# A change to a kernel

A Trainium2 kernel in raw Bass. Each change is traced through the code before it is run; then its result is given, and at the end why.

## The inputs

The reference program's inputs, by name, type and shape:

~~~text
L0_attn_x: float32 [1, 4096, 256]
L0_attn_w_in_local: float32 [768, 256]
L0_attn_b_in_local: float32 [768]
L0_attn_w_out_local: float32 [256, 256]
L0_attn_b_out_local: float32 [256]
L0_attn_w_in_global: float32 [768, 256]
L0_attn_b_in_global: float32 [768]
L0_attn_w_out_global: float32 [256, 256]
L0_attn_b_out_global: float32 [256]
L0_ffn_gate_weight: float32 [32, 256]
L0_ffn_e_score_correction_bias: float32 [32]
L0_ffn_experts_gate_up: float32 [32, 256, 256]
L0_ffn_experts_down: float32 [32, 256, 128]
L0_ffn_shared_gate_w: float32 [256, 256]
L0_ffn_shared_up_w: float32 [256, 256]
L0_ffn_shared_down_w: float32 [256, 256]
~~~

## The kernel

This version passes the check below. Parts that the changes do not touch are left out, as marked.

~~~python
from contextlib import ExitStack
import numpy as np
import concourse.bass as bass
from concourse import mybir
F32 = mybir.dt.float32
I32 = mybir.dt.int32
U32 = mybir.dt.uint32
ALU = mybir.AluOpType
ACT = mybir.ActivationFunctionType
X_AXIS = mybir.AxisListType.X
P = 128
D = 256
KC = D // P
T = 4096
NT = T // P
E = 32
I = 128
SI = 256
TOPK = 6
# ... lines 20 to 23 left out
HALF = 0.5
SEG = 64
NSEG = T // SEG
HL, HDL = 8, 32
HG, HDG = 4, 64
EPS = 1e-5
ROW = D + 2 * E
# ... lines 31 to 37 stand in the diff
    if isinstance(value, int) and value <= 0:
        return
    eng.wait_ge(sem, value)
def by_pairs(eng, n, body):
    body(0, 0)
    body(1, 1)
    with eng.Fori(1, n // 2) as pair:
        body(pair * 2, 0)
        body(pair * 2 + 1, 1)
# ... lines 47 to 60 left out
class Steps:
    def __init__(self, eng, sem):
        self.eng, self.sem, self.base, self.n = eng, sem, 0, 0
    def rebase(self, base):
        self.base, self.n = base, 0
    def did(self, ins):
        ins.then_inc(self.sem, 1)
        self.n += 1
    def sync(self):
        self.eng.wait_ge(self.sem, self.base + self.n)
    def then(self, ins):
        self.did(ins)
        self.sync()
def build(nc, x_in, gate_t, gate_bias, wgu_in, wdn_in, wsg_in, wsu_in, wsd_in,
          wi_l, bi_l, wo_l, bo_l, wi_g, bi_g, wo_g, bo_g, out):
    ctx = ExitStack()
    with ctx:
        def sb(name, shape, dt=F32):
            return ctx.enter_context(nc.sbuf_tensor(name, shape, dt))
        def sem(name):
            return ctx.enter_context(nc.semaphore(name))
        rows_dram = nc.dram_tensor("dispatch_rows", [E * CAP, ROW], F32).ap()
        answers_dram = nc.dram_tensor("answers", [T * TOPK, D], F32).ap()
        xnt_dram = nc.dram_tensor("normed_transposed", [NT, P, D], F32).ap()
        wgu = sb("wgu", [P, KC, E * 2 * I])
        wdn = sb("wdn", [P, E * D])
# ... lines 87 to 97 left out
        ident = sb("ident", [P, P])
        ones = sb("ones", [P, P])
        before = sb("before", [P, P])
# ... lines 101 to 103 left out
        iota_e = sb("iota_e", [P, E])
        iota_cap = sb("iota_cap", [P, E])
        iota_thr = sb("iota_thr", [P, E])
        iota_blk = sb("iota_blk", [P, 2])
# ... lines 108 to 127 left out
        mrep = sb("mrep", [P, 2, E + 8 - TOPK])
        slotm = sb("slotm", [P, 2, E])
        nth = sb("nth", [P, 2, E])
        sel = sb("sel", [P, 3, E])
        cw = sb("cw", [P, 2, E])
        csum = sb("csum", [P, 3, 2])
# ... lines 134 to 141 stand in the diff
        rows = blk
        xbt = sb("xbt", [P, 2, D])
        sg = sb("sg", [P, 2, I])
        hb = sb("hb", [P, 2, I])
# ... lines 146 to 171 left out
        diag_twice = flat[:, E * E:E * E + 2 * P].rearrange("p (h b) -> p h b", h=2)
        skip = flat[:, E * E + 2 * P:E * E + 4 * P]
        more_rows = flat[:, E * E + 4 * P:E * E + 4 * P + 4 * ROW].rearrange("p (q r) -> p q r", q=4)
        more_answers = flat[:, 0:4 * D].rearrange("p (q d) -> p q d", q=4)
        def block_rows(q):
            return blk[:, q, :] if q < 4 else more_rows[:, q - 4, :]
        def block_answers(q):
# ... lines 179 to 184 stand in the diff
            v = flat[:, at[0]:at[0] + n]
            at[0] += n
            if len(shape) == 2:
# ... lines 188 to 190 left out
        kt = sb("kt", [P, 2, 2 * P])[:]
        qt = [t[:].rearrange("p j s -> p (j s)").rearrange("p (m n) -> p m n", m=2) for t in (hsh, ssg)]
        ssub = share(HL, SEG)
# ... lines 194 to 209 left out
        vv = sb("vv", [P, 2, D])
# ... lines 211 to 213 left out
        prob = sb("prob", [P, HL, SEG])
# ... lines 215 to 223 left out
        ps = ctx.enter_context(nc.psum_tensor("ps", [P, 8, 512], F32))
# ... lines 225 to 230 left out
        consts = sem("consts")
        vstep = sem("vector_step")
        vpassed = sem("vector_passed")
# ... lines 234 to 239 stand in the diff
                self.xn = s("rt_xn")
                self.xt = s("rt_xt")
                self.xts = s("rt_xts")
                self.store = [s("rt_store0"), s("rt_store1")]
                self.lg = s("rt_lg")
                self.ex = s("rt_ex")
                self.sel = s("rt_sel")
                self.rk = s("rt_rk")
# ... lines 248 to 254 stand in the diff
                    self.sh_sg = s("sh_sg")
                    self.sh_h = s("sh_h")
                    self.sh_d = s("sh_d")
# ... lines 258 to 263 stand in the diff
                s = lambda name: sem(f"{name}_{n}")
                self.cnt = s("tb_diag")
# ... lines 266 to 272 stand in the diff
                self.staged = s("ex_staged")
                self.gu = s("ex_gu")
                self.sg = s("ex_sg")
# ... lines 276 to 282 stand in the diff
                s = lambda name: sem(f"{name}_{n}")
                self.ans = [[s(f"cb_ans{part}_{j}") for j in range(2)] for part in range(2)]
                self.early = s("cb_early")
                self.xs = [s(f"cb_xs{q}") for q in range(2)]
                self.gu = s("cb_gu")
# ... lines 288 to 303 left out
        X = [ExpertSems(n) for n in range(2)]
# ... lines 305 to 359 left out
        def load_experts(sp, p):
# ... lines 361 to 363 left out
            for k in range(2):
                sp.dma_start(rows_dram[bass.ds(p * (2 * CAP) + k * CAP, P), :], padt[:]).then_inc(padded, 16)
            sp.dma_start(wdn[:, bass.ds(p * (2 * D), 2 * D)], wdn_in[:, bass.ds(p * (2 * D), 2 * D)]
                         ).then_inc(ld_exp, 16)
            for c in range(KC):
                part = bass.ds(p * (4 * I), 4 * I)
                sp.dma_start(wgu[:, c, part], wgu_in[c][:, part]).then_inc(ld_exp, 16)
        def sp_route(sp, s, more=None):
# ... lines 372 to 382 left out
            with sp.Fori(1, NT // 2) as p:
                pair(p)
        def sp_experts(sp, r, s):
            sp.wait_ge(s.tab, 1)
            for q in range(4):
# ... lines 388 to 404 stand in the diff
                sp.wait_ge(x.scat[q], 16 * (NB // ANSWERS))
            for i in range(NT):
                j = i % 3
# ... lines 408 to 421 left out
        def sp_combine(sp, x, s):
# ... lines 423 to 434 left out
            for q in range(ANSWERS):
                sp.wait_ge(x.scat[q], 16 * (NB // ANSWERS))
            for i in range(NT):
                load_answers(i)
                p = i // 2
                if i == 1:
                    sp.wait_ge(x.tx, NB)
                    sp.wait_ge(x.pick, 2 * NB)
                    load_pair(8)
                    load_pair(9)
                elif i % 2 and 9 <= p + 1 < NT // 2 - 2:
                    sp.wait_ge(s.gu, p + 1)
# ... lines 447 to 452 left out
        def make_consts(pool):
# ... lines 454 to 464 left out
            pool.affine_select(out=before[:], in_=ones[:], compare_op=ALU.is_gt, fill=0.0, base=0,
                               pattern=[[1, P]], channel_multiplier=-1).then_inc(consts, 1)
            for g in range(2):
                st.then(pool.memset(share_of[g * SEG:(g + 1) * SEG, g:g + 1], 1.0 / SEG))
            pool.sem_inc(consts, 1)
            def iota(dst, pattern, first, mul):
                pool.iota(dst, pattern=pattern, base=first, channel_multiplier=mul,
# ... lines 472 to 478 stand in the diff
        N_CONST = 9
        def pool_route_fours(pool, s):
            def pair(p, q0):
                pool.wait_ge(s.slots, p + 1)
                pool.wait_ge(s.rx, p + 1)
                pool.sem_inc(s.take, 1)
                for m in range(2 * TOPK):
                    if m == 4 and pair_exists(p + 2) and not (isinstance(p, int) and p == 0):
                        pool.wait_ge(s.xn, p * 2 + 6)
                        pool.sem_inc(s.take, 1)
                    if m == 8 and pair_exists(p + 1):
                        pool.wait_ge(s.sel, p + 2)
                        pool.sem_inc(s.take, 1)
# ... lines 492 to 496 left out
        def pool_route_paced(pool, s):
            def step_of(i, k):
                return ((a_s, i + 1), (a_o, i), (a_qk, i + 3), (a_out, i), (a_v, i + 2), (a_pt, i + 1))[k]
            def pair(p, q0):
                pool.wait_ge(s.slots, p + 1)
                pool.wait_ge(s.rx, p + 1)
                pool.sem_inc(s.take, 1)
                for t in range(2):
                    i = p * 2 + (6 + t)
                    for k in range(TOPK):
                        if exists(i):
                            event, value = step_of(i, k)
                            if not isinstance(value, int) or value <= NT:
                                pool.wait_ge(event, value)
                                pool.sem_inc(s.take, 1)
# ... lines 512 to 520 left out
        def pool_experts(pool, s):
            with pool.Fori(0, NB // ANSWERS) as g:
                for q in range(ANSWERS):
                    pool.wait_ge(s.y, g * ANSWERS + (q + 1))
                    pool.sem_inc(s.take, 1)
# ... lines 526 to 529 left out
        def pool_sum(pool, s):
            for i in range(NT):
                two = sums_of[i % 3][1]
                pool.wait_ge(s.ans[1][i % 3], 16 * (i // 3 + 1))
                pool.tensor_tensor(two[:, 0:D], two[:, 0:D], two[:, D:], ALU.add).then_inc(s.pair, 1)
        def pool_combine(pool, s):
            def body(i, j):
                for k, sums in enumerate((two_sums[j][:, 0, :], two_sums[j][:, 1, :], third_sum[j])):
                    pool.wait_ge(s.red, i * 2 + (1 if k < 2 else 2))
                    if k:
                        pool.wait_ge(s.part, i * 3 + k)
                    pool.sem_inc(ppassed, 1)
                    pool.tensor_tensor(xtile(i), xtile(i), sums, ALU.add).then_inc(s.part, 1)
# ... lines 543 to 549 left out
        def mm(out_, lhs, rhs, start=True, stop=True):
            return nc.tensor.matmul(out_, lhs, rhs, start=start, stop=stop)
        def pe_route_t(pe, s, i, q, bank=RT):
# ... lines 553 to 588 left out
        def pe_route(pe, s):
# ... lines 590 to 600 left out
            def body(p, k):
                if isinstance(p, int) and p == 0:
                    pe_route_rk(pe, s, p, VO)
                    pe_shared_gu(pe, s, 1, 1)
                    transposed(1, 1 - k)
                    for t in range(2):
                        pe_shared_dn(pe, s, t, t)
                    gate_up(1)
                    pe.wait_ge(s.rkr, 1)
                    pe_route_rk(pe, s, 1, VO)
                    return
                transposed(p + 1, 1 - k)
                if not (isinstance(p, int) and p == 1):
                    pe.wait_ge(s.rkr, p)
                    pe_route_rk(pe, s, p, VO)
                for t in range(2):
                    pe_shared_dn(pe, s, p * 2 + t, t)
                gate_up(p + 1)
# ... lines 619 to 625 left out
        def pe_table(pe, s):
            pe.wait_ge(s.cnt, 1)
            for k in range(4):
                m = mm(ps[:, 0, k * P:(k + 1) * P], ones[:], diag[:, k, :])
            for h in range(2):
                m = mm(ps[:, 1, h * P:(h + 1) * P], ones[:], diag_twice[:, h, :])
            m.then_inc(s.bc, 1)
        TX, GU, DN = 0, 2, 6
# ... lines 634 to 642 stand in the diff
                b = q % LOADS
                pe.wait_ge(s.ld[b], loaded(s, n, b))
# ... lines 645 to 653 stand in the diff
                        for c in range(KC):
                            g = mm(ps[:, GU + q % 4, half * P:(half + 1) * P],
# ... lines 656 to 670 stand in the diff
        def pe_experts_run(pe, s):
# ... lines 672 to 681 stand in the diff
                if p < 8:
                    pe.wait_ge(s.early, 16 * len(FETCHED))
                elif p < NT // 2 - 1:
                    pe.wait_ge(s.xs[p % 2], 16 * ((p - 8) // 2 + 1))
                positive(pe, s.h, p - 1)
                for k in range(4):
                    for c in range(KC):
                        m = mm(ps[:, 2 * (p % 2) + k // 2, (k % 2) * 2 * P:(k % 2 + 1) * 2 * P].rearrange(
                            "p (i t) -> p i t", i=2), wsgu[:, c, k * P:(k + 1) * P],
                            pair_rows(p)[:, :, c * P:(c + 1) * P], start=(c == 0), stop=(c == KC - 1))
                m.then_inc(s.gu, 1)
            def down(i):
                pe.wait_ge(s.h, i // 2 + 1)
                positive(pe, s.sum, i - 3)
                for c in range(SI // P):
                    at_ = c * 2 * P + (i % 2) * P
# ... lines 698 to 706 left out
        def pe_sum(pe, s):
            def body(i, q):
                j = i % 3
                four = sums_of[j][0]
                pe.wait_ge(s.ans[0][j], 16 * (i // 3 + 1))
                positive(pe, s.sum, i - 3)
                for k in range(4):
                    m = mm(ps[:, q, 0:D], ident[:], four[:, k * D:(k + 1) * D], start=(k == 0), stop=(k == 3))
                m.then_inc(s.four, 1)
# ... lines 716 to 738 left out
            def last_means():
                pe.wait_ge(m_w, NT // 4)
                pe.wait_ge(a_xts, 4)
                mm(ps[:, EARLY, 0:NSEG], ones[:], minus_mean[:].rearrange("p n g -> p (n g)")).then_inc(g_p, 1)
# ... lines 743 to 803 left out
        def pe_qk(pe, n, half, done, k, bank=QK):
# ... lines 805 to 823 left out
        def pe_t2(pe, i, bank=T2, at_=AFTER_S):
# ... lines 825 to 830 left out
        def pe_out(pe, i):
            pe.wait_ge(a_ots, i + 1)
            positive(pe, a_x2, i)
            first = isinstance(i, int) and i < 2
# ... lines 835 to 844 left out
        def pe_mix(pe, i, j):
# ... lines 846 to 848 left out
            for g in range(2):
                for r in range(4):
                    for half, bank in enumerate((HD, VO)):
                        keys, at_ = slice(half * SEG, (half + 1) * SEG), g * P + r * HDL
# ... lines 853 to 855 left out
        def pe_attend(pe, i, j, k, between):
            def turn(place):
                if place in between:
                    between[place]()
# ... lines 860 to 901 left out
        def pe_pass_b(pe, s, last_means):
            def body(p, k):
                def first():
                    if pair_exists(p - 2):
                        pe.wait_ge(s.ex, p - 1)
                    pe_route_t(pe, s, p * 2 - 2, 2 * (1 - k))
                def ranks():
                    if pair_exists(p - 2):
                        pe.wait_ge(a_ex, min(p * 2 + 2, NT) if isinstance(p, int) else p * 2 + 2)
                        pe_route_rk(pe, s, p - 2, RK_ATTEND)
                def second():
                    pe_route_lg(pe, s, p * 2 - 2, 2 * (1 - k))
                    pe_route_t(pe, s, p * 2 - 1, 2 * (1 - k) + 1)
                def before_prob():
                    ranks()
                    if pair_exists(p - 1):
                        second()
                odd = {}
                odd["before prob"] = before_prob
                if pair_exists(p - 1):
                    odd["after v"] = first
                    odd["last"] = lambda: pe_route_lg(pe, s, p * 2 - 1, 2 * (1 - k) + 1)
                if pair_exists(p - 3):
                    pe.wait_ge(s.rkr, p - 2)
                if pair_exists(p):
                    even = {}
                    if isinstance(p, int) and p < 2:
                        even, more = beside[2 * p], beside[2 * p + 1]
                        odd = {place: (lambda a=odd.get(place), b=more.get(place): [f() for f in (a, b) if f])
                               for place in ("after scores", "after qk", "after v", "before prob", "last")}
                    pe_attend(pe, p * 2, 0, k, even)
                    pe_attend(pe, p * 2 + 1, 1, k, odd)
                else:
                    if p == NT // 2:
                        pe_mix(pe, NT - 1, 1)
                        pe_out(pe, NT - 1)
                    ranks()
                    if pair_exists(p - 1):
                        first()
                        second()
                        odd["last"]()
            beside = [{"after scores": lambda: pe_t2(pe, 3, EARLY, 0), "after qk": last_means,
                       "before prob": lambda: pe.wait_ge(g_v, 1)},
# ... lines 945 to 949 left out
        def act_route_xt(act, s, i, q, bank=RT):
            j = q % 2
            act.wait_ge(s.xt, i + 1)
# ... lines 953 to 956 left out
            act.copy(xnt[:, j, :], ps[:, bank, 0:D]).then_inc(s.xts, 1)
# ... lines 958 to 962 left out
        def act_route_rows(act, s, p, k):
# ... lines 964 to 966 left out
            act.copy(rows[:, 2 * k:2 * k + 2, 0:D], xn[:, 2 * k:2 * k + 2, :]).then_inc(s.rx, 1)
        def act_route(act, s):
# ... lines 969 to 978 left out
            def body(p, k):
                if isinstance(p, int) and p == 0:
                    act_route_rows(act, s, p, k)
                    shared(p)
                    transposed(p + 1, 1 - k)
                else:
                    shared(p)
                    transposed(p + 1, 1 - k)
                    act_route_rows(act, s, p, k)
# ... lines 988 to 990 left out
            pairs_by_two(act, body, NT // 2)
        def act_experts(act, s):
            def xt_copy(n, j):
                act.wait_ge(s.tx, n + 1)
                positive(act, s.gu, n - 1)
                act.copy(xbt[:, j, :], ps[:, TX + j, 0:D]).then_inc(s.xt, 1)
            expert = [act.alloc_register(f"staged_expert{j}_{s.n}") for j in range(2)]
            def stage(n, j):
# ... lines 999 to 1004 stand in the diff
                positive(act, s.h, n - 1)
# ... lines 1006 to 1013 stand in the diff
            for j in range(2):
                act.reg_load(expert[j], itab[0:1, j:j + 1])
            xt_copy(0, 0)
            stage(0, 0)
            xt_copy(1, 1)
            stage(1, 1)
# ... lines 1020 to 1030 stand in the diff
                positive(act, s.h, p - 1)
                act.activation(pair_ssg[p % 2], ps[:, 2 * (p % 2), :], ACT.Silu).then_inc(s.sg, 1)
        def act_exp_table(act, x):
            act.wait_ge(x.h, NB)
            act.activation(sg[:, 0, 0:1], ones[:, 0:1], ACT.Exp)
        def act_late(act):
            for t in range(2):
                act.copy(late[t][:].rearrange("s (g t) -> s g t", g=2),
                         ident[0:NSEG, 2 * t:2 * t + 2].unsqueeze(2).to_broadcast([NSEG, 2, SEG])
                         ).then_inc(late_s, 1)
        def act_seg_exp(act):
            act.wait_ge(g_v, 4)
            act.activation(seg_sub[0:NSEG, 0:HG, :], seg_sub[0:NSEG, HG:2 * HG, :], ACT.Exp,
                           scale=float(HDG) ** -0.5).then_inc(g_a, 1)
        def act_v(act, i, j):
            act.wait_ge(a_v, i + 1)
            positive(act, a_o, i - 1)
            act.copy(vv[:, j, :], ps[:, VO, V0:V0 + D]).then_inc(a_vs, 1)
        def act_qk(act, p, half, k, bank=QK):
            act.wait_ge(a_qk, p * 2 + 1 + half)
# ... lines 1051 to 1057 left out
        def act_heads(act, i):
            act.wait_ge(a_o, i + 1)
            positive(act, a_out, i)
            act.copy(ot.rearrange("p (c q) -> p c q", c=KC), ps[:, HD:VO + 1, 0:P]).then_inc(a_ots, 1)
# ... lines 1062 to 1064 left out
        def act_xt(act, i, n, bank=T2, at_=AFTER_S):
            act.wait_ge(a_xt, i + 1)
            positive(act, a_v, i - 3)
            act.copy(rows_t(n), ps[:, bank, at_:at_ + D]).then_inc(a_xts, 1)
        def act_prob(act, i):
            act.wait_ge(a_pt, i + 1)
            positive(act, a_o, i)
            act.copy(pt.rearrange("p (g r) q -> p g (r q)", g=2), ps[:, QK:QK + 2, 0:4 * SEG]).then_inc(a_pts, 1)
        def act_attend(act, i, p, j, k, between):
            def turn(place):
                if place in between:
                    between[place]()
# ... lines 1077 to 1082 left out
            for h in range(HL):
                r, c = h % 4, h // 4
                at_ = 2 * r + c
                a = act.activation(ssub[:, at_, :], ps[:, r, c * SEG:(c + 1) * SEG], ACT.Exp,
                                   bias=nmax[:, h:h + 1], scale=float(HDL) ** -0.5,
                                   accum_out=psum_[:, at_:at_ + 1])
# ... lines 1089 to 1098 left out
        def act_pass_b(act, s):
            def body(p, k):
                even, odd = {}, {}
                if isinstance(p, int) and p == 1:
                    even["first"] = lambda: act_seg_exp(act)
                if pair_exists(p - 2):
                    even["first"] = lambda: act_route_ex(act, s, p - 2)
                if pair_exists(p - 1):
                    odd["after v"] = lambda: act_route_xt(act, s, p * 2 - 2, 2 * (1 - k))
                def last():
                    if pair_exists(p - 1):
                        act_route_xt(act, s, p * 2 - 1, 2 * (1 - k) + 1)
                    if pair_exists(p - 2):
                        act_route_rows(act, s, p - 2, k)
                odd["last"] = last
                if pair_exists(p):
                    act_attend(act, p * 2, p, 0, k, even)
                    act_attend(act, p * 2 + 1, p, 1, k, odd)
                else:
                    act_route_ex(act, s, p - 2)
                    if p == NT // 2:
                        act_prob(act, NT - 1)
                        act_heads(act, NT - 1)
                        for t in range(2):
                            act_route_xt(act, s, p * 2 - 2 + t, 2 * (1 - k) + t)
                    act_route_rows(act, s, p - 2, k)
# ... lines 1125 to 1134 left out
        def inverse_root(st, var, y, a, b, steps=3):
# ... lines 1136 to 1152 left out
        def v_statistics(v, st, i, n, steps=3, at=0):
# ... lines 1154 to 1162 left out
            which = slice(at, at + n)
# ... lines 1164 to 1236 left out
        def v_pairs(v, st, body, last, steps, rest=2):
# ... lines 1238 to 1250 left out
        def v_route(v, st, s):
# ... lines 1252 to 1255 left out
            def hidden(p):
                for t in range(2):
                    v.wait_ge(s.sh_sg, p * 2 + t + 1)
                    positive(v, s.sh_d, p * 2 + t - 1)
                    v.tensor_tensor(hsh[:, t, :], ssg[:, t, :], ps[:, SHARED_GU + t, SI:2 * SI],
                                    ALU.mult).then_inc(s.sh_h, 1)
            def add_shared(p):
                for t in range(2):
                    v.wait_ge(s.sh_d, p * 2 + t + 1)
                    v.scalar_tensor_tensor(out=xtile(p * 2 + t), in0=ps[:, SHARED_DN + t, 0:D], scalar=HALF,
                                           in1=xtile(p * 2 + t), op0=ALU.mult, op1=ALU.add).then_inc(s.sh_x, 1)
            def body(p, k):
                if isinstance(p, int) and p == 0:
                    v_norm(v, s, 1, 1, 2)
                    v_route_groups(v, st, s, 0)
                    v_route_six(v, st, s, 0)
                    v_route_weights(v, st, s, 0, 0)
                    v_route_ranks(v, st, s, 0, VO)
                    v_route_slots(v, st, s, 0, 0)
                    hidden(0)
                    v.wait_ge(ld_x[1], 16)
                    statistics(2)
                    v_norm(v, s, 2, 0, 0)
                    v_route_groups(v, st, s, 1)
                    v_route_six(v, st, s, 1)
                    v_route_weights(v, st, s, 1, 1)
                    v_route_ranks(v, st, s, 1, VO)
                    v_route_slots(v, st, s, 1, 1)
                    add_shared(0)
                    return
                if isinstance(p, int) and p == 1:
                    hidden(1)
                    add_shared(1)
                    v.wait_ge(ld_x[2], 16)
                    return
                if pair_exists(p + 1):
                    v_norm(v, s, p + 1, 1 - k, 2 - 2 * k)
                v_route_groups(v, st, s, p)
                v_route_six(v, st, s, p)
                hidden(p)
                v_route_ranks(v, st, s, p, VO)
                v_route_weights(v, st, s, p, k)
                v_route_slots(v, st, s, p, k)
                add_shared(p)
                if k == 0:
                    statistics(p + 2)
            v.wait_ge(ld_x[0], 16)
            v_statistics(v, st, 0, 2)
            v_norm(v, s, 0, 0, 0)
# ... lines 1305 to 1345 stand in the diff
            start = st.base + st.n
            st.rebase(start)
            def pick(n, q):
                b = q % LOADS
                v.wait_ge(s.ld[b], loaded(s, n, b))
                positive(v, s.pick, n * 2)
                positive(v, s.y, n - 3)
                for k, (col, out_) in enumerate(((COL_W, wcol), (COL_DEST, dcol))):
                    v.scalar_tensor_tensor(
                        out=picked[:, k, :], in0=iota_e[:], scalar=etab[:, bass.ds(n, 1)],
                        in1=block_rows(b)[:, col:col + E], op0=ALU.is_equal, op1=ALU.mult,
                        accum_out=out_[:, q:q + 1]).then_inc(s.pick, 1)
            def step(n, q, m=None):
                j = q % 2
                if m is None or n < NB:
                    v.wait_ge(s.sg, n + 1)
                    positive(v, s.d, n - 1)
                    v.tensor_tensor(hb[:, j, :], ps[:, GU + q % 4, P:2 * P], sg[:, j, :], ALU.mult).then_inc(s.h, 1)
                if m is None or n >= 2:
                    at_, k = (q + 6) % 8, (q + 6) % 8 % ANSWERS
# ... lines 1366 to 1368 left out
                    st.did(v.tensor_tensor(didx[:, k:k + 1], dcol[:, at_:at_ + 1], skip[:, bass.ds(n - 2, 1)], ALU.add))
                    v.wait_ge(s.d, n - 1)
                    v.wait_ge(s.pick, n * 2 - 2)
                    v.tensor_scalar(block_answers(k), ps[:, DN + j, 0:D], wcol[:, at_:at_ + 1], None, ALU.mult).then_inc(s.y, 1)
                    st.sync()
                if m is None or n + 2 < NB:
                    pick(n + 2, (q + 2) % 8)
            pick(0, 0)
# ... lines 1377 to 1388 stand in the diff
                v.wait_ge(s.pair, i + 1)
                v.tensor_tensor(xtile(i), sums_of[i % 3][1][:, 0:D], xtile(i), ALU.add).then_inc(s.own, 1)
            def stats_of(i):
# ... lines 1392 to 1394 left out
                st.did(v.bn_stats(stats[:], xtile(i)))
# ... lines 1396 to 1399 left out
            def roots(g, turn):
# ... lines 1401 to 1405 left out
                else:
                    newton(st, rstd4[:], a, b, 1)
                    if turn == 3:
# ... lines 1409 to 1413 left out
                        v.scalar_tensor_tensor(out=minus_mean[:, four, :], in0=share_rstd[:, four, :], scalar=-1.0,
                                               in1=mv[:, four, 0:1].to_broadcast([P, 4, 2]),
                                               op0=ALU.mult, op1=ALU.mult).then_inc(m_w, 1)
            def final(i, q):
                v.wait_ge(s.own, i + 1)
                v.wait_ge(s.four, i + 1)
                v.tensor_tensor(xtile(i), ps[:, q, 0:D], xtile(i), ALU.add).then_inc(s.sum, 1)
            def body(g, q):
                i = g * 4 + q
                done, turn = (g - 1, q - 1) if q else (g - 2, 3)
                if exists(i):
                    if exists(i - 2):
                        stats_of(i - 2)
                    own(i)
                    if i in (12, 14):
                        v_xn2(v, (i - 12) // 2)
                    if exists(i - 2):
                        finish_stats((q + 2) % 4)
                    if exists(i - 1):
                        final(i - 1, (q + 3) % 4)
                elif i == NT:
                    v_xn2(v, 2)
                    stats_of(NT - 2)
                    finish_stats(2)
                if 0 <= done < NT // 4:
                    roots(done, turn)
                if i == NT:
                    final(NT - 1, 3)
                    v_xn2(v, 3)
                    stats_of(NT - 1)
                    finish_stats(3)
# ... lines 1445 to 1538 left out
        def v_attend(v, st, i, between):
            def turn(place):
                if place in between:
                    between[place]()
# ... lines 1543 to 1560 left out
        def v_pass_b(v, st, s, last_roots):
            def body(p, k):
                even, odd = {}, {}
# ... lines 1564 to 1619 left out
        def _(sp):
# ... lines 1621 to 1633 left out
        def _(pool):
# ... lines 1635 to 1642 left out
        def _(pe):
# ... lines 1644 to 1656 left out
        def _(act):
# ... lines 1658 to 1667 left out
        def _(v):
# ... lines 1669 to 1709 left out
~~~

## The check

Each version is built for the chip and then run in the instruction-level simulator with its race detector on. The run must end, and the outputs must be finite and agree with the reference within bounds. A version can fail by a data race, a semaphore race, a deadlock, NaN or inf, wrong values, a read of memory that it has not written, or a refusal by the build. The simulator fills memory that was never written with NaN and refuses most reads of bytes that still belong to an earlier tile.

## Change 1, to the kernel above

~~~diff
--- before.py
+++ after.py
@@ -31,7 +31,9 @@
 COL_W, COL_DEST = D, D + E
 CAP = P + T
 NOWHERE = 2 * T * TOPK
-NB = 224
+WHOLE = T * TOPK // P
+MIXED = E // 2
+NB = WHOLE + MIXED
 MAGIC = 0x5F3759DF
 FILLER, CHOSEN = -3.0e38, 3.0e38
 def positive(eng, sem, value):
@@ -134,8 +136,10 @@
         slot = sb("slot", [P, 2, E])
         base = sb("base", [P, E])
         idx = sb("idx", [P, 4, 8], I32)
-        tbl = sb("tbl", [P, 6, E])
-        tcol = sb("tcol", [P, 12])
+        tbl = sb("tbl", [P, 8, E])
+        tcol = sb("tcol", [P, 16])
+        lent = sb("lent", [P, E])
+        half_of = sb("half_of", [P, 3])
         etab = sb("etab", [P, 2 * P])
         itab = sb("itab", [1, 4 * P], I32)
         blk = sb("blk", [P, 4, ROW])
@@ -179,6 +183,10 @@
             return yb[:, q, :] if q < 4 else more_answers[:, q - 4, :]
         staged = flat[:, E * E + 4 * P:E * E + 4 * P + 2 * KC * 2 * I].rearrange(
             "p (j c i) -> p j c i", j=2, c=KC)
+        def turned_hidden(j):
+            return kt[:, j, 0:P]
+        def upper_down(k):
+            return vv[:, k, :] if k < 2 else prob[:].rearrange("p h k -> p (h k)")[:, (k - 2) * D:(k - 1) * D]
         at = [0]
         def share(*shape):
             n = int(np.prod(shape))
@@ -234,6 +242,7 @@
         ppassed = sem("pool_passed")
         pstep = sem("pool_step")
         block = ctx.enter_context(nc.Block())
+        taken = sem("pool_taken")
         class RouteSems:
             def __init__(self, n):
                 s = lambda name: sem(f"{name}_{n}")
@@ -248,7 +257,7 @@
                 self.rkr = s("rt_rkr")
                 self.rx = s("rt_rx")
                 self.slots = s("rt_slots")
-                self.take = s("rt_take")
+                self.take = taken
                 self.scat = [s(f"rt_scat{q}") for q in range(4)]
                 if n == 0:
                     self.sh_gu = s("sh_gu")
@@ -258,6 +267,7 @@
                     self.sh_x = s("sh_x")
         LOADS, ANSWERS = 4, 8
         row_loads = [sem(f"ex_ld{q}") for q in range(LOADS)]
+        down_loads = [sem(f"ex_dn{q}") for q in range(4)]
         class ExpertSems:
             def __init__(self, n):
                 self.n = n
@@ -266,7 +276,11 @@
                 self.bc = s("tb_bc")
                 self.tab = s("tb_tab")
                 self.ld = row_loads
-                self.loaded_by_now = n * 16 * (NB // LOADS)
+                self.loaded_by_now = n * 16 * (WHOLE + 2 * MIXED) // LOADS
+                self.dn = down_loads
+                self.downs_by_now = n * 16 * MIXED // 4
+                self.th = s("ex_th")
+                self.ht = s("ex_ht")
                 self.tx = s("ex_tx")
                 self.xt = s("ex_xt")
                 self.pick = s("ex_pick")
@@ -276,7 +290,7 @@
                 self.h = s("ex_h")
                 self.d = s("ex_d")
                 self.y = s("ex_y")
-                self.take = s("ex_take")
+                self.take = taken
                 self.scat = [s(f"ex_scat{q}") for q in range(ANSWERS)]
         class CombineSems:
             def __init__(self, n):
@@ -388,17 +402,54 @@
                 sp.wait_ge(r.scat[q], 16 * TOPK * (NT // 4))
             sp.wait_ge(padded, 16 * E)
             sp.wait_ge(ld_small, N_SMALL)
-            def body(g, peeled):
+            first = [sp.alloc_register(f"first{k}_{s.n}") for k in range(2)]
+            ahead = [sp.alloc_register(f"first_half{k}_{s.n}") for k in range(16)]
+            def fetch(reg, n):
+                sp.reg_load(reg, itab[0:1, bass.ds(n + 2 * P, 1)])
+            def row_of(reg):
+                return sp.snap(reg, min_val=0, max_val=E * CAP - P)
+            def freed(n):
+                positive(sp, s.tx, n - (LOADS - 1))
+                positive(sp, s.pick, n * 2 - (2 * LOADS - 2))
+            def load(n, q, m=None):
+                at_ = row_of(first[q % 2])
+                if m is None or n + 1 < WHOLE:
+                    fetch(first[1 - q % 2], n + 1)
+                freed(n)
+                sp.dma_start(block_rows(q), rows_dram[bass.ds(at_, P), :]).then_inc(s.ld[q], 16)
+            def load_mixed(m):
+                n = WHOLE + m
+                freed(n)
+                for k in range(2):
+                    reg = ahead[(2 * m + k) % 16]
+                    sp.dma_start(block_rows(n % LOADS)[k * SEG:(k + 1) * SEG, :],
+                                 rows_dram[bass.ds(row_of(reg), SEG), :]).then_inc(s.ld[n % LOADS], 16)
+                    if m + 8 < MIXED:
+                        fetch(reg, WHOLE + 2 * (m + 8) + k)
+            upper = sp.alloc_register(f"upper_{s.n}")
+            def load_down(m):
+                n = WHOLE + m
+                sp.reg_load(upper, itab[0:1, bass.ds(WHOLE + 2 * m + 1, 1)])
+                if m >= 4:
+                    sp.wait_ge(s.d, n - 3)
+                e = sp.snap(upper, min_val=0, max_val=E - 1)
+                sp.dma_start(upper_down(n % 4), wdn_in[:, bass.ds(e * D, D)]).then_inc(s.dn[n % 4], 16)
+            fetch(first[0], 0)
+            for n in range(LOADS):
+                load(n, n, m=0)
+            with sp.Fori(1, WHOLE // LOADS - 4) as g:
                 for q in range(LOADS):
-                    n = g * LOADS + q
-                    first = sp.value_load(itab[0:1, bass.ds(n + 2 * P, 1)], min_val=0, max_val=E * CAP - P)
-                    if not peeled:
-                        sp.wait_ge(s.tx, n - (LOADS - 1))
-                        sp.wait_ge(s.pick, n * 2 - (2 * LOADS - 2))
-                    sp.dma_start(block_rows(q), rows_dram[bass.ds(first, P), :]).then_inc(s.ld[q], 16)
-            body(0, True)
-            with sp.Fori(1, NB // LOADS) as g:
-                body(g, False)
+                    load(g * LOADS + q, q)
+            for k, n in enumerate(range(WHOLE - 4 * LOADS, WHOLE)):
+                load(n, n % LOADS, m=0)
+                fetch(ahead[k], WHOLE + k)
+            for m in range(4):
+                load_down(m)
+            for m in range(MIXED + 4):
+                if m < MIXED:
+                    load_mixed(m)
+                if m >= 8:
+                    load_down(m - 4)
         def sp_sum(sp, x, s):
             ans_v = answers_dram.rearrange("(n p k) d -> n p (k d)", p=P, k=TOPK)
             for q in range(ANSWERS):
@@ -472,7 +523,7 @@
                           allow_small_or_imprecise_dtypes=True).then_inc(consts, 1)
             iota(iota_e[:], [[1, E]], 0, 0)
             iota(iota_cap[:], [[CAP, E]], P, 0)
-            iota(iota_thr[:], [[P, E]], 0, 0)
+            iota(iota_thr[:], [[P, E]], SEG, 0)
             iota(iota_blk[:], [[P, 2]], 0, 1)
             iota(tok6[:], [[TOPK * P, NT]], -1, TOPK)
             iota(magic[:], [[0, 1]], MAGIC, 0)
@@ -634,9 +685,12 @@
         def loaded(s, n, b):
             per = 16 // LOADS
             first = s.loaded_by_now
+            if isinstance(n, int) and n >= WHOLE:
+                return first + 16 * (WHOLE // LOADS) + 32 * ((n - WHOLE) // LOADS + 1)
             return first + 16 * (n // LOADS + 1) if isinstance(n, int) else n * per + (first + 16 - per * b)
         def pe_experts(pe, s):
             expert = [pe.alloc_register(f"expert{j}_{s.n}") for j in range(2)]
+            lower = [pe.alloc_register(f"lower_expert{j}_{s.n}") for j in range(3)]
             pe.wait_ge(s.tab, 1)
             pe.wait_ge(ld_exp, 16 * 3 * (NT // 2))
             def tx(n, q):
@@ -645,9 +699,36 @@
                 for c in range(KC):
                     m = pe.transpose(ps[:, TX + q % 2, c * P:(c + 1) * P], block_rows(b)[:, c * P:(c + 1) * P], ident[:])
                 m.then_inc(s.tx, 1)
+            def mixed_gate_up(n):
+                j = n % 2
+                e = pe.snap(lower[n % 3], min_val=0, max_val=E - 1)
+                pe.wait_ge(s.staged, n + 1)
+                pe.wait_ge(s.xt, n + 1)
+                for c in range(KC):
+                    for half, weights in enumerate((wgu[:, c, bass.ds(e * (2 * I), 2 * I)], staged[:, j, c, :])):
+                        g = mm(ps[half * SEG:(half + 1) * SEG, GU + n % 4, 0:2 * I],
+                               xbt[:, j, c * P + half * SEG:c * P + (half + 1) * SEG],
+                               weights, start=(c == 0), stop=(c == KC - 1))
+                g.then_inc(s.gu, 1)
+            def mixed_turn(n):
+                pe.wait_ge(s.h, n + 1)
+                pe.transpose(ps[:, TX + n % 2, D:D + P], hb[:, n % 2, :], ident[:]).then_inc(s.th, 1)
+            def mixed_down(n):
+                e = pe.snap(lower[n % 3], min_val=0, max_val=E - 1)
+                pe.wait_ge(s.ht, n - WHOLE + 1)
+                pe.wait_ge(s.dn[n % 4], s.downs_by_now + 16 * ((n - WHOLE) // 4 + 1))
+                pe.wait_ge(s.y, n - 1)
+                for half, weights in enumerate((wdn[:, bass.ds(e * D, D)], upper_down(n % 4))):
+                    g = mm(ps[half * SEG:(half + 1) * SEG, DN + n % 2, 0:D],
+                           turned_hidden(n % 2)[:, half * SEG:(half + 1) * SEG], weights)
+                g.then_inc(s.d, 1)
+            def mixed_expert(n):
+                pe.reg_load(lower[n % 3], itab[0:1, bass.ds(WHOLE + 2 * (n - WHOLE), 1)])
             def step(n, q, m=None):
                 j = q % 2
-                if m is None or n < NB:
+                if m is not None and WHOLE <= n < NB:
+                    mixed_gate_up(n)
+                elif m is None or n < WHOLE:
                     pe.wait_ge(s.staged, n + 1)
                     pe.wait_ge(s.xt, n + 1)
                     for half in range(2):
@@ -656,15 +737,21 @@
                                    staged[:, j, c, half * I:(half + 1) * I],
                                    xbt[:, j, c * P:(c + 1) * P], start=(c == 0), stop=(c == KC - 1))
                     g.then_inc(s.gu, 1)
-                if m is None or n >= 2:
+                if m is not None and WHOLE <= n - 1 < NB:
+                    mixed_turn(n - 1)
+                if m is not None and n - 2 >= WHOLE:
+                    mixed_down(n - 2)
+                elif m is None or n >= 2:
                     e = pe.snap(expert[j], min_val=0, max_val=E - 1)
                     pe.wait_ge(s.h, n - 1)
                     positive(pe, s.y, n - 3)
                     mm(ps[:, DN + j, 0:D], hb[:, j, :], wdn[:, bass.ds(e * D, D)]).then_inc(s.d, 1)
                 if m is None or n + 2 < NB:
                     tx(n + 2, (q + 2) % 8)
-                if m is None or 1 <= n < NB + 1:
+                if m is None or 1 <= n < WHOLE + 1:
                     pe.reg_load(expert[1 - j], itab[0:1, bass.ds(n - 1, 1)])
+                if m is not None and WHOLE <= n + 1 < NB:
+                    mixed_expert(n + 1)
             tx(0, 0)
             tx(1, 1)
             return step
@@ -672,10 +759,10 @@
             step = pe_experts(pe, s)
             for n in range(8):
                 step(n, n, m=0)
-            with pe.Fori(1, NB // 8 - 1) as g:
+            with pe.Fori(1, WHOLE // 8 - 1) as g:
                 for q in range(8):
                     step(g * 8 + q, q)
-            for n in range(NB - 8, NB + 2):
+            for n in range(WHOLE - 8, NB + 2):
                 step(n, n % 8, m=0)
         def pe_combine(pe, s):
             def gate_up(p):
@@ -999,6 +1086,9 @@
                 e = act.snap(expert[j], min_val=0, max_val=E - 1)
                 positive(act, s.gu, n - 1)
                 act.copy(staged[:, j, :, :], wgu[:, :, bass.ds(e * (2 * I), 2 * I)]).then_inc(s.staged, 1)
+            def turn(n):
+                act.wait_ge(s.th, n - WHOLE + 1)
+                act.copy(turned_hidden(n % 2), ps[:, TX + n % 2, D:D + P]).then_inc(s.ht, 1)
             def step(n, q, m=None):
                 j = q % 2
                 act.wait_ge(s.gu, n + 1)
@@ -1006,8 +1096,13 @@
                 act.activation(sg[:, j, :], ps[:, GU + q, 0:P], ACT.Silu).then_inc(s.sg, 1)
                 if m is None or n + 2 < NB:
                     stage(n + 2, j)
+                if m is not None and WHOLE <= n - 1:
+                    turn(n - 1)
+                if m is None or n + 2 < NB:
                     xt_copy(n + 2, j)
-                if m is None or n + 3 < NB:
+                if m is not None and WHOLE <= n + 3 < NB:
+                    act.reg_load(expert[1 - j], itab[0:1, bass.ds(2 * (n + 3) - WHOLE + 1, 1)])
+                elif m is None or n + 3 < NB:
                     act.reg_load(expert[1 - j], itab[0:1, bass.ds(n + 3, 1)])
             act.wait_ge(s.tab, 1)
             act.wait_ge(ld_exp, 16 * 3 * (NT // 2))
@@ -1020,11 +1115,12 @@
             act.reg_load(expert[0], itab[0:1, 2:3])
             for n in range(4):
                 step(n, n, m=0)
-            with act.Fori(1, NB // 4 - 1) as g:
+            with act.Fori(1, WHOLE // 4 - 1) as g:
                 for q in range(4):
                     step(g * 4 + q, q)
-            for n in range(NB - 4, NB):
+            for n in range(WHOLE - 4, NB):
                 step(n, n % 4, m=0)
+            turn(NB - 1)
         def act_combine(act, s):
             for p in range(NT // 2):
                 act.wait_ge(s.gu, p + 1)
@@ -1305,41 +1401,87 @@
             v_statistics(v, st, 2, 2, at=2)
             v.wait_ge(ld_gate, 32)
             v_pairs(v, st, body, NT // 2, 2 * ROUTE_STEPS + 20)
+        def halves_of_partitions(v, st):
+            odd, upper, nth_ = (tcol[:, k:k + 1] for k in range(3))
+            st.did(v.tensor_reduce(odd, ident[:, SEG:].rearrange("p (m k) -> p k m", k=2)[:, 1, :], X_AXIS, ALU.add))
+            st.did(v.tensor_reduce(upper, ident[:, SEG:], X_AXIS, ALU.add))
+            st.then(v.tensor_scalar(nth_, iota_blk[:, 0:1], -float(SEG), None, ALU.add))
+            st.did(v.tensor_scalar(half_of[:, 2:3], odd, float(SEG), None, ALU.mult))
+            st.then(v.tensor_scalar(half_of[:, 0:1], upper, float(CAP), -float(CAP), ALU.mult, ALU.add))
+            st.did(v.tensor_tensor(half_of[:, 0:1], half_of[:, 0:1], nth_, ALU.add))
+            st.then(v.scalar_tensor_tensor(out=nth_, in0=nth_, scalar=upper, in1=odd, op0=ALU.mult, op1=ALU.add))
+            st.then(v.scalar_tensor_tensor(out=half_of[:, 1:2], in0=nth_, scalar=-HALF, in1=iota_blk[:, 1:2],
+                                           op0=ALU.mult, op1=ALU.add))
         def v_table(v, st, r, s):
+            if s is X[0]:
+                halves_of_partitions(v, st)
             cnt, nb, cum = tbl[:, 0, :], tbl[:, 1, :], tbl[:, 2, :]
+            over, which = tbl[:, 5, :], tbl[:, 6, :]
             st.then(v.tensor_tensor(cnt, base[:], iota_cap[:], ALU.subtract))
             st.then(v.tensor_tensor(cmp_[:], cnt.unsqueeze(2).to_broadcast([P, E, E]),
                                     iota_thr[:].unsqueeze(1).to_broadcast([P, E, E]), ALU.is_gt))
             st.then(v.tensor_reduce(nb, cmp_[:], X_AXIS, ALU.add))
-            st.then(v.tensor_tensor_scan(cum, ones[:, 0:E], nb, 0.0, ALU.mult, ALU.add))
+            st.did(v.tensor_tensor_scan(cum, ones[:, 0:E], nb, 0.0, ALU.mult, ALU.add))
+            st.then(v.scalar_tensor_tensor(out=lent[:], in0=nb, scalar=-float(P), in1=cnt, op0=ALU.mult, op1=ALU.add))
+            st.then(v.tensor_scalar(lent[:], lent[:], 0.0, None, ALU.is_gt))
+            st.then(v.tensor_tensor_scan(over, ones[:, 0:E], lent[:], 0.0, ALU.mult, ALU.add))
+            mixed, left, at_, whole, off = (tcol[:, 8 + k:9 + k] for k in range(5))
+            st.then(v.tensor_scalar(left, cum[:, E - 1:E], -float(WHOLE), 0.0, ALU.add, ALU.max))
+            st.then(v.scalar_tensor_tensor(out=left, in0=left, scalar=-2.0, in1=half_of[:, 0:1], op0=ALU.mult, op1=ALU.add))
+            st.did(v.tensor_scalar(mixed, left, 0.0, None, ALU.is_ge))
+            st.then(v.tensor_tensor(over, over, cum, ALU.subtract))
+            st.then(v.scalar_tensor_tensor(out=which, in0=over, scalar=mixed, in1=cum, op0=ALU.mult, op1=ALU.add))
+            st.then(v.tensor_tensor(at_, left, half_of[:, 1:2], ALU.subtract))
+            st.then(v.scalar_tensor_tensor(out=at_, in0=at_, scalar=mixed, in1=half_of[:, 1:2],
+                                           op0=ALU.mult, op1=ALU.add))
+            st.then(v.tensor_tensor(off, half_of[:, 2:3], mixed, ALU.mult))
             for h in range(2):
                 ge, start = tbl[:, 3, :], tbl[:, 4, :]
-                ecol, scol, fcol = (tcol[:, 3 * h + k:3 * h + k + 1] for k in range(3))
-                lcol = tcol[:, 8 + h:9 + h]
-                st.then(v.tensor_scalar(ge, cum, iota_blk[:, h:h + 1], None, ALU.is_le))
+                ecol, scol, fcol = (tcol[:, k:k + 1] for k in range(3))
+                lcol, tcol_ = tcol[:, 3:4], tcol[:, 4:5]
+                place, ends = (iota_blk[:, 0:1], cum) if h == 0 else (at_, which)
+                st.then(v.tensor_scalar(ge, ends, place, None, ALU.is_le))
                 st.did(v.tensor_reduce(ecol, ge, X_AXIS, ALU.add))
-                st.then(v.tensor_tensor(start, ge, cum, ALU.mult))
+                st.then(v.tensor_tensor(start, ge, ends, ALU.mult))
                 st.then(v.tensor_reduce(scol, start, X_AXIS, ALU.max))
-                st.then(v.tensor_tensor(fcol, iota_blk[:, h:h + 1], scol, ALU.subtract))
+                st.then(v.tensor_tensor(fcol, place, scol, ALU.subtract))
+                if h:
+                    st.then(v.scalar_tensor_tensor(out=start, in0=iota_e[:], scalar=ecol, in1=nb,
+                                                   op0=ALU.is_equal, op1=ALU.mult, accum_out=whole))
+                    st.then(v.scalar_tensor_tensor(out=fcol, in0=whole, scalar=mixed, in1=fcol,
+                                                   op0=ALU.mult, op1=ALU.add))
                 st.then(v.tensor_scalar(fcol, fcol, float(P), None, ALU.mult))
-                st.then(v.tensor_scalar(tcol[:, 6 + h:7 + h], ecol, float(CAP), None, ALU.mult))
-                st.then(v.tensor_tensor(fcol, fcol, tcol[:, 6 + h:7 + h], ALU.add))
+                st.then(v.tensor_scalar(tcol_, ecol, float(CAP), None, ALU.mult))
+                st.then(v.tensor_tensor(fcol, fcol, tcol_, ALU.add))
                 st.then(v.scalar_tensor_tensor(out=start, in0=iota_e[:], scalar=ecol, in1=base[:],
                                                op0=ALU.is_equal, op1=ALU.mult, accum_out=lcol))
                 st.then(v.tensor_scalar(lcol, lcol, -2.0 * P, None, ALU.add))
-                st.did(v.tensor_tensor(tcol[:, 10 + h:11 + h], fcol, lcol, ALU.subtract))
+                if h:
+                    st.then(v.scalar_tensor_tensor(out=lcol, in0=mixed, scalar=float(SEG), in1=lcol,
+                                                   op0=ALU.mult, op1=ALU.add))
+                st.then(v.tensor_tensor(tcol_, fcol, lcol, ALU.subtract))
+                if h:
+                    st.then(v.tensor_tensor(tcol_, tcol_, off, ALU.add))
                 st.then(v.tensor_tensor(fcol, fcol, lcol, ALU.min))
-                st.then(v.tensor_scalar(fcol, fcol, float(P), None, ALU.add))
-                st.then(v.tensor_scalar(fcol, fcol, 0.0, None, ALU.max))
+                st.then(v.tensor_scalar(fcol, fcol, float(P), 0.0, ALU.add, ALU.max))
+                if h:
+                    st.then(v.tensor_tensor(fcol, fcol, half_of[:, 2:3], ALU.add))
+                    st.then(v.tensor_tensor(fcol, fcol, off, ALU.subtract))
                 st.then(v.tensor_scalar(ecol, ecol, float(E - 1), None, ALU.min))
                 st.did(v.tensor_scalar(diag[:, h, :], ident[:], ecol, None, ALU.mult))
                 st.did(v.tensor_scalar(diag[:, 2 + h, :], ident[:], fcol, None, ALU.mult))
-                st.then(v.tensor_scalar(diag_twice[:, h, :], ident[:], tcol[:, 10 + h:11 + h], None, ALU.mult))
+                st.then(v.tensor_scalar(diag_twice[:, h, :], ident[:], tcol_, None, ALU.mult))
             v.sem_inc(s.cnt, 1)
             v.wait_ge(s.bc, 1)
-            st.did(v.tensor_copy(etab[:], ps[:, 0, 0:2 * P]))
-            st.did(v.tensor_scalar(skip, ps[:, 1, 0:2 * P], iota_blk[:, 0:1], float(NOWHERE),
+            st.did(v.tensor_copy(etab[:, 0:WHOLE], ps[:, 0, 0:WHOLE]))
+            st.did(v.tensor_scalar(skip[:, 0:WHOLE], ps[:, 1, 0:WHOLE], iota_blk[:, 0:1], float(NOWHERE),
                                    ALU.is_gt, ALU.mult))
+            for k in range(2):
+                rows_ = slice(k * SEG, (k + 1) * SEG)
+                of_half = lambda bank: ps[rows_, bank, WHOLE:NB + MIXED].rearrange("p (m k) -> p m k", k=2)[:, :, k]
+                st.did(v.tensor_copy(etab[rows_, WHOLE:NB], of_half(0)))
+                st.did(v.tensor_scalar(skip[rows_, WHOLE:NB], of_half(1), iota_blk[rows_, 0:1], float(NOWHERE),
+                                       ALU.is_gt, ALU.mult))
             st.then(v.tensor_copy(itab[:], ps[0:1, 0, :]))
             v.sem_inc(s.tab, 1)
         def v_experts(v, st, s):
@@ -1377,12 +1519,12 @@
             pick(1, 1)
             for n in range(16):
                 step(n, n % 8, m=0)
-            with v.Fori(2, NB // 8 - 1) as g:
+            with v.Fori(2, WHOLE // 8 - 1) as g:
                 for q in range(8):
                     st.rebase(g * 8 + (start + q - 2))
                     step(g * 8 + q, q)
-            st.rebase(start + NB - 8 - 2)
-            for n in range(NB - 8, NB + 2):
+            st.rebase(start + WHOLE - 8 - 2)
+            for n in range(WHOLE - 8, NB + 2):
                 step(n, n % 8, m=0)
         def v_sum(v, st, s):
             def own(i):
~~~

### Trace

1. Hunks in order.
 - Constants: NB from 224 to WHOLE + MIXED = 192 + 16 = 208.
 - Tiles: tbl grows to 8 rows, tcol to 16; lent and half_of are new.
 - turned_hidden lives in kt, upper_down in vv and prob.
 - Semaphores: one `taken` replaces rt_take and ex_take; ex_dn, ex_th and ex_ht are new.
 - `loaded_by_now` is recomputed.
 - SP: block loads become register prefetch plus half loads and down-weight loads.
 - iota_thr has base SEG.
 - PE: mixed gate-up, turn and down. ACT: turn and a new stage register. Vector: halves_of_partitions, v_table and loop bounds.

2. Block counts. T*TOPK = 24576, /128 = 192. The threshold counts cnt > 64 + 128k, so a remainder of 1 to 64 becomes one "lent" half and a larger remainder a whole block. With W wholes and L lent halves, 128W + 64L can exceed 24576 only by padding. Writing remainder r: a whole-rounded expert wastes under 64 rows, a half wastes under 64. Total waste is below 32*64 = 2048 rows = 16 blocks, so W + L/2 < 208. If W < 192, whole slots go spare. With W = 192 - a, L ≤ 32 halves fit the 32 half slots. With W > 192, the excess wholes each use two halves: 2(W-192) + L < 32. The capacity holds.

3. Pipeline divisibility. WHOLE//8 = 24 and WHOLE//4 = 48. PE runs n 0..7, Fori 1..22 covering 8..183, then 184..209. ACT runs 0..3, Fori 1..46 covering 4..187, then 188..207. Vector runs 0..15, Fori 2..22 covering 16..183, then 184..209. SP runs 0..3, Fori 1..43 covering 4..175, then 176..191, then mixed. No gap. The Vector rebase is start + 184 - 2 = start + 182 with one st step per n ≥ 2, which agrees.

4. Row-load counts. Per buffer and stage: whole loads 48*16 = 768; mixed blocks 4 per buffer at 32 each = 128; total 896. `n * 16 * (192 + 32) // 4` = n*896. For n ≥ 192, `first + 768 + 32*((n-192)//4+1)` gives 800 for n = 192 and 896 for n = 204. Both halves must arrive. For a register n, the value is n*4 + first + 16 - 4b, correct when n ≡ b mod 4.

5. Do SP loads overrun a buffer? `freed(n)` waits tx ≥ n-3 and pick ≥ 2n-6. Block n-4 needs tx count n-3 and pick count 2(n-3). Both close it. Two half loads on one semaphore share a count; the waiter wants the full sum, and the next block's load in the buffer follows freed, which implies consumption. Closed.

6. SP registers. load(n) takes first[q%2], then fetches n+1 into the other. For n = 191 there is no fetch. The ahead registers at n = 176..191 take columns 192..207, which are halves of m = 0..7. load_mixed(m) refetches WHOLE + 2(m+8) + k into the same slot; m = 7 gives 192+30+1 = 223. itab's last index is 256+223, within 4*P = 512. The snap occurs before the reload, and `dma_start` is issued before the reload on the same sequencer.

7. Down loads. load_down(0..3) go ahead of the mixed loop. n = 192+m, buffer m%4. At m ≥ 8 the loop calls load_down(m-4): 4 through 15 for m up to 19. The wait is s.d ≥ n-3; block n-4 done means d ≥ n-3. Closed. SP order: load_mixed(8) requires tx ≥ 197 and pick ≥ 394 and comes before load_down(4), block 196. tx(196) is issued in PE step 194 and tx(200) in step 198. load_mixed(8), block 200, needs tx of 196, done in step 194. load_down(4) needs d ≥ 193, i.e. mixed_down(192) in PE step 194. mixed_down(196) occurs in PE step 198, before its tx(200). Then load_mixed(9), block 201, waits tx ≥ 198, needing tx(197) in step 195. No cycle: mixed_down(195) uses a preloaded buffer, and load_down(4) needs nothing past step 194. For m = 15: load_mixed of 207 needs tx(203), step 201; load_down(11), block 203, needs d ≥ 200, step 201. PE step 205 needs down 203 and then tx(207). No deadlock.

8. Down-load counts: four per buffer at 16 = 64; downs_by_now = n*16*16//4 = 64n; wait 16*((n-192)//4+1). Correct. Buffer n%4 equals m%4 since 192 is divisible by 4.

9. Who else uses vv, prob and kt? Stage 0 experts follow the first route; the attend pass later writes vv through act_v, prob on Vector and kt. Are the stage-0 reads finished before? The attend work lies behind sum, which waits on scatters of all blocks, and y 208 implies d 208. For stage 1, load_down(0..3) overwrites vv and prob with no wait of its own, but SP first waits `r.scat` for every route pair and s.tab; pass-B routing follows attention of tile NT-1, whose prob feeds the transposes. The last route tiles depend on that output, so those reads are complete. kt likewise is read by the scores. Closed as far as printed.

10. PE mixed step. xbt columns c*P+half*SEG as stationary give 64 output partitions at 0 or 64, 256 columns: gate and up for tokens on partitions. Both halves use start in the same bank but in different quadrants, so accumulation in the order lower c0, upper c0, lower c1, upper c1 is safe by the Trainium skill's PSUM page: groups in different quadrants of one bank are independent. A K of 128 means the same row tile. sg = Silu of columns 0:P, up in P:2P; hb is [token, i]. Stage weights are [p, c, 2I], the gate-then-up order that the whole path also uses.

11. Transpose: `ps[:, TX+n%2, D:D+P]` with TX at 0 and 1. The bank also holds tx data in columns 0:256. In PE step n, mixed_turn(n-1) writes bank (n-1)%2, then tx(n+2) writes bank n%2. Could ACT be reading bank (n-1)%2 at the turn? ACT's xt_copy(n+1) reads that bank. tx(n+1) was issued in step n-1. PE step n has waited xt ≥ n+1, covering xt_copy(n), not n+1. mixed_turn(n-1) waits h ≥ n, i.e. Vector's hb(n-1), which follows sg(n-1). ACT step n-1 order: activation sg(n-1), stage(n+1), turn(n-2), xt_copy(n+1). So sg(n-1) is released before xt_copy(n+1), while PE proceeds to mixed_turn(n-1) after h ≥ n. Does any wait in PE order xt_copy(n+1) before the transpose?

12. With n = 194: PE step 194 waits staged ≥ 195 and xt ≥ 195, does gate-up(194), then mixed_turn(193) waits h ≥ 194 and writes bank 1, columns 256:384, partitions 0-127. ACT step 193 runs sg(193), stage(195), turn(192), xt_copy(195) reading bank 1 columns 0:256, xt becoming 196. Nothing on PE up to mixed_turn(193) needs xt 196. h ≥ 194 needs only sg ≥ 194 and hb. ACT xt_copy(195) waits tx ≥ 196, issued in PE step 193, before. So PE write and ACT read in one bank and all quadrants are unordered, both over different bytes.

13. Is ACT sure to be past it or not? After sg(193), ACT performs the [128,2,256] stage copy, the turn and the xt copy. PE gate-up(194) needs staged(194), from ACT step 192, and is already available; hb(193) on Vector takes roughly 0.3 µs. stage(195) is 512 columns, so PE's transpose probably comes before or around turn(192)/xt_copy(195). turn(192) reads bank 0, different. xt_copy(195) also has no wait for th ≥ 2: it waits tx ≥ 196 and gu ≥ 194. The Trainium skill's PSUM page says two engines on one bank and quadrant collide even at disjoint columns, reads included, so a semaphore guard by bank is needed. None is here.

14. Same question for the tx write against the turn read: tx(n+2) in step n writes bank n%2; turn(n-2) reads bank n%2. mixed_down(n-2) before it waits ht ≥ n-1-WHOLE, covering turn(n-2). Closed. In the other bank, the gap stands.

15. Other places. `taken` is incremented only by the Pool. halves_of_partitions: p in the upper half gives half_of[0] = p-64, else p-64-CAP+CAP-...; lower gives -CAP+p-64, negative, so mixed = 0. Upper first = 2·excess compare: sound. dcol for half blocks comes from etab by partition rows, matching the 64-row loads. v_table's reads of `nb` and `cum` follow st.then waits.
 - turn(n-1) writes kt buffer (n-1)%2; the reader mixed_down(n-3) is finished only if something orders it. ACT step n waits gu ≥ n+1, after PE's step n-1 mixed_down(n-3) in issue order, so it is complete. hb rewritten at step n waits d ≥ n-1, and the turn preceded. Closed.

16. Weighing: counts, indices and progress hold. The open access is mixed_turn(n-1) writing bank TX+(n-1)%2 while ACT's xt_copy(n+1) reads it, for n = 193..205. The forecast is a PSUM bank race reported by the detector, with a pass possible only if it judges by bytes, since columns 0:256 and 256:384 are disjoint.

Verdict before the run: it fails with a data race (chance of passing: 32 in 100).

### Result

The version failed with a data race.

~~~text
PsumBankConflict: PSUM bank conflict (core 0): PE WRITE(ps) and the earlier Activation READ(ps) both use PSUM bank 0, partitions 0-31, and nothing orders them: the earlier instruction is Activation instruction #680 and engine PE is only synchronized with Activation instructions through #678.
Prior Instruction I-7695 : ACT TensorCopy wait:S[ex_gu_0]>=193 out=[dt.float32@xbt_set:[[512, 128], [1, 256]]] in=[dt.float32@ps_set:[[4096, 128], [1, 256]]]  update:S[ex_xt_0]++1
Current Instruction I-3789 :  PE Matmult wait:S[ex_h_0]>=193 out=[dt.float32@ps_set+256:[[4096, 128], [1, 128]]] in=[dt.float32@ident_set:[[128, 128], [1, 128]], dt.float32@hb_set:[[256, 128], [1, 128]]] start_tensor_calc=True stop_tensor_calc=True is_transpose=True tile_size=(128, 128) tile_position=(0, 0)  update:S[ex_th_0]++1
~~~

## Trying a fix

Steps 11 to 13 found this fault. The PE write waiting for `ex_h_0` at 193 is `mixed_turn(192)`; the Activation read waiting for `ex_gu_0` at 193 is `xt_copy(194)`. Both use bank 0. The turn must wait until `s.xt` counts that copy: n + 3, capped at NB.

~~~diff
--- before.py
+++ after.py
@@ -712,4 +712,5 @@
                 g.then_inc(s.gu, 1)
             def mixed_turn(n):
+                pe.wait_ge(s.xt, min(n + 3, NB))
                 pe.wait_ge(s.h, n + 1)
                 pe.transpose(ps[:, TX + n % 2, D:D + P], hb[:, n % 2, :], ident[:]).then_inc(s.th, 1)
~~~

The wait orders each turn after the copy of the block two ahead, the last ACT read of that bank. That copy needs only the preceding PE step's `tx`, gate-up and turn, so no cycle appears. The cap of 208 equals the total of copies. The later `turn` read is already covered by `s.ht`. Left-out users of `kt`, `vv` and `prob`, or a value error in the table, could still surface. Chance of passing: 77 in 100.

The patched version passed the check.

The run confirms that `min(n + 3, NB)` closes the conflict without deadlock; the patched version was not run on a chip. It cures the fault, giving up the turn's overlap with that copy. "each turn" is too wide: blocks 206 and 207 have no copy two ahead, and gate-up(207) already waited for 208. "needs only" is false: ACT also waits for Vector, `positive(act, s.h, n - 1)`. The forecast's left-out users stay unread.

## Why change 1 failed

The Trainium skill's PSUM page and the detector judge by bank and quadrant, so disjoint columns (256:384 against 0:256) still conflict. Before the change only `tx` wrote the TX banks in PE's expert steps, and the wait for `xt` at n + 1 in `step` put `tx(n + 2)` after `xt_copy(n)`. `mixed_turn` had no such wait.

A run on a chip would go wrong if the accesses overlapped: the page measures `PSUM_COLLISION`, status 1004, and mostly wrong data for the colliding reader.

The trace in hindsight. The verdict was right. Steps 11 and 12 decided it.

Step 16 is false in "for n = 193..205". `xt_copy(n + 1)` exists up to block 207, so n runs 193..206, fourteen pairs. The first, n = 193, is the reported one; step 12 worked the next, in bank 1.

Step 16's doubt whether the detector judges by bytes is settled: disjoint columns were refused.

Step 1 is false in "a new stage register" on ACT: the mixed blocks load the same two `expert` registers, from other columns of `itab`. Step 12's "needs only" is too narrow: before `hb(193)` Vector also waits for `d` at 192, through `positive(v, s.d, n - 1)`, which does not order the copy either.

Step 13's "roughly 0.3 µs" is an estimate, and the fault does not rest on it. Step 9 on `vv`, `prob` and `kt`, and step 15 on `taken`, rested partly on left-out lines; the patched version, which keeps those parts, raises nothing there in the simulator.

To carry over. When a change adds a TensorE, ScalarE or VectorE access to a PSUM bank already in use, find every other engine's access to that bank and quadrant and check that a wait orders each one; disjoint columns do not help.
